# A change to a kernel

A Trainium2 kernel in raw Bass. Each change is traced through the code before it is run; then its result is given, and at the end why.

## The inputs

From the reference program:

~~~python
kernel_name = 'mk_macaron_d1_jaxref_r4_87b581'
_drawn_inputs = setup_inputs
def setup_inputs(seed: int=0):
    np.random.seed(seed)
    _w = jnp.asarray
    def _L0_attn_setup():
        import jax, jax.numpy as jnp
        import numpy as np
        EPS = 1e-15
        HEAD_DIM = 32
        PAD_VAL = 1.0
        key = jax.random.key(seed)
        k1, k2, k3, k4 = jax.random.split(key, 4)
        B, N, C = (2, 1024, 512)
        s = 1.0 / np.sqrt(C).astype(np.float32)
        x = jax.random.normal(k1, (B, N, C), jnp.float32)
        w_qkv = jax.random.normal(k2, (3 * C, C), jnp.float32) * s
        w_proj = jax.random.normal(k3, (C, C), jnp.float32) * s
        b_proj = jax.random.normal(k4, (C,), jnp.float32) * 0.01
        return {'x': x, 'w_qkv': w_qkv, 'w_proj': w_proj, 'b_proj': b_proj}
    _L0_attn_in = _L0_attn_setup()
    def _L0_ffn_setup():
        import jax, jax.numpy as jnp
        import numpy as np
        GROUP_SIZE = 64
        def ternary_quant(w_fp32, g=GROUP_SIZE):
            w = w_fp32.astype(jnp.bfloat16)
            w_g = w.reshape(-1, g)
            scale = jnp.clip(jnp.mean(jnp.abs(w_g), axis=-1, keepdims=True), 1e-08, None)
            q = jnp.clip(jnp.round(w_g / scale), -1, 1)
            w_hat = (q * scale).reshape(w.shape)
            return w + jax.lax.stop_gradient(w_hat - w)
        def rms_norm(x):
            eps = jnp.finfo(x.dtype).eps.astype(jnp.float32)
            xf = x.astype(jnp.float32)
            inv = jax.lax.rsqrt(jnp.mean(xf * xf, axis=-1, keepdims=True) + eps)
            return (xf * inv).astype(x.dtype)
        key = jax.random.key(seed)
        k1, k2, k3 = jax.random.split(key, 3)
        B, S, D = (2, 512, 512)
        H = 4 * D
        x = jax.random.normal(k1, (B, S, D), dtype=jnp.float32).astype(jnp.bfloat16)
        w_gate_up = jax.random.normal(k2, (2 * H, D), dtype=jnp.float32) * 0.02
        w_proj = jax.random.normal(k3, (D, H), dtype=jnp.float32) * 0.02
        return {'x': x, 'w_gate_up': w_gate_up, 'w_proj': w_proj}
    _L0_ffn_in = _L0_ffn_setup()
    _d = {'L0_attn_x': _L0_attn_in['x'], 'L0_attn_w_qkv': _L0_attn_in['w_qkv'], 'L0_attn_w_proj': _L0_attn_in['w_proj'], 'L0_attn_b_proj': _L0_attn_in['b_proj'], 'L0_ffn_w_gate_up': _L0_ffn_in['w_gate_up'], 'L0_ffn_w_proj': _L0_ffn_in['w_proj']}
    _x0 = _d['L0_attn_x']
    _d['L0_attn_x'] = jax.random.normal(jax.random.fold_in(jax.random.key(seed), 1), (4, 512, 512), dtype=_x0.dtype)
    del _x0
    return _d
def setup_inputs(seed=0):
    import zlib
    import numpy as np
    out = dict(_drawn_inputs(seed))
    spreads = {}
    factors = {'L0_attn_b_proj': 6.522}
    for name, (base, spread) in spreads.items():
        noise = np.random.default_rng([zlib.crc32(name.encode()), seed]).standard_normal(out[name].shape)
        drawn = base * np.exp(spread * noise) if base else spread * noise
        out[name] = jnp.asarray(drawn.astype(out[name].dtype))
    for name, factor in factors.items():
        out[name] = (out[name] * factor).astype(out[name].dtype)
    return out
~~~

## The kernel

This version passes the check below. Parts that the changes do not touch are left out, as marked.

~~~python
from contextlib import ExitStack
import concourse.bass as bass
from concourse import mybir
F32, F16, BF16 = mybir.dt.float32, mybir.dt.float16, mybir.dt.bfloat16
U16, U32 = mybir.dt.uint16, mybir.dt.uint32
ALU, ACT, AX = mybir.AluOpType, mybir.ActivationFunctionType, mybir.AxisListType
P = 128
BLOCKS, TOK, D = 4, 512, 512
HID = 2048
TILES = TOK // P
DC = D // P
HC = HID // P
# ... lines 13 to 18 left out
UNITS = 16
HEAD = 32
HPG = P // HEAD
HEADS = DC * HPG
V_W = HEAD + 1
V_TILE = HEADS * V_W
V_AT = TILES * D
Q_AT = V_AT + TILES * V_TILE
NEAR_AT = Q_AT + DC * TOK
CREDIT = 2
HALF = D // 2
FORMS = 7
WIDE = FORMS * HALF
SPAN = WIDE // 2
WEIGHT_PAIRS = 6
# ... lines 34 to 40 left out
LAYER = BLOCKS * TILES
# ... lines 42 to 47 left out
def gu_out(i):
    return -GU_OUT if TILES <= i < EARLY else GU_OUT
PAIRED = (0, 2, 1, 3)
def is_attention(m):
    return 4 <= m < 8
def place_of(m, t):
    return TILES * m + (PAIRED.index(t) if is_attention(m) else t)
# ... lines 55 to 61 stand in the diff
PARTS = (("one", 0), ("two", 0), ("four", 0), ("one", 1), ("relu22", 0), ("c12", 0), ("two", 1), ("four", 1),
         ("one", 2), ("relu22", 1), ("c12", 1), ("two", 2), ("relu11", 2), ("four", 2), ("relu22", 2), ("c12", 2),
         ("relu21", 2))
SUMMED = (("c11", 0), ("c22", 0), ("c21", 0), ("c11", 1), ("c22", 1), ("c21", 1), ("c11", 2), ("c22", 2), ("c21", 2))
def product_no(b, s, p):
    return len(PRODUCTS) * b + PRODUCTS.index((s, p)) + 1
def part_no(b, what, s):
    return len(PARTS) * b + PARTS.index((what, s)) + 1
def summed_no(b, what, s):
    return len(SUMMED) * b + SUMMED.index((what, s)) + 1
def square_no(i, q):
    return (q * EARLY + i if i < EARLY else 4 * i + q) + 1
# ... lines 74 to 80 stand in the diff
def norms(p):
    return [t for t in range(TILES) if NORM_STEP[t] == p]
def step_pairs(p, behind=0, before=None):
    first = max(0, pairs_until(p - 1) - (behind if before is None else before))
    last = max(0, pairs_until(p) - behind)
    return [divmod(j, EARLY) for j in range(first, last if p < PIECES else 4 * EARLY)]
BEHIND = {i: (i - 2,) for i in range(18, FFN_TILES)}
BEHIND.update({8: (4,), 9: (5,), 10: (6, 7), 11: (8,), 12: (9, 10), 13: (11,), 14: (12,), 15: (13,), 16: (), 17: ()})
def proj_uses():
# ... lines 90 to 97 left out
    for b in range(BLOCKS):
# ... lines 99 to 108 left out
    for t in range(TILES):
        att[BLOCKS - 1, t] = at
# ... lines 111 to 119 left out
FFN_USE, KV_USE, ATT_USE = proj_uses()
def units_summed(i, q=None):
    first, count = {8: (0, 6), 9: (6, 6), 10: (12, 4)}.get(i, (0, 0))
    cuts = [first + count * k // QH for k in range(QH + 1)]
    return range(cuts[0], cuts[QH]) if q is None else range(cuts[q], cuts[q + 1])
def pairs_cut(i):
    return range(2 * (i - 12), 2 * (i - 12) + 2) if 12 <= i < LAYER - 1 else range(0)
def pair_units(n):
    return (DC + n, 2 * DC + n) if n < DC else (n - DC + 2, n - DC)
def pair_loads(n):
    return sum(2 if k < DC else 2 * HPG for k in range(n + 1))
class Steps:
    def __init__(self, engine, sem):
        self.engine, self.sem, self.n = engine, sem, 0
    def done(self, instruction):
        instruction.then_inc(self.sem, 1)
        self.n += 1
        self.engine.wait_ge(self.sem, self.n)
def macaron_kernel(nc, x_in, w_qkv, w_proj, b_proj, w_gate_up, w_down, out):
    ctx = ExitStack()
    def sb(name, shape, dt):
# ... lines 141 to 143 left out
    def sem(name):
        return ctx.enter_context(nc.semaphore(name))
    with ctx:
        gu_w = sb("gu_w", [P, QH, 2, DC, 512], BF16)
        down_w = sb("down_w", [P, HC, D], BF16)
        xs = sb("xs", [P, BLOCKS * TILES * D], F32)
        slots = sb("slots", [P, 8 * HID], F32)
        att_w = sb("att_w", [P, 2 * DC * UNITS * P], F16)
        xT0 = sb("xT", [P, TILES, 2, DC, P], F16)
        x_buf = sb("x_buf", [P, 2 * WIDE], F32)
        silu = sb("silu", [P, 2, TOK], F32)
        o_buf = sb("o_buf", [P, 2, D], F32)
        aw = sb("aw", [P, 4 * D], F32)
        group_ones = sb("group_ones", [P, P], BF16)
        kvs = sb("kvs", [P, DC, 2 * HEAD], F32)
# ... lines 159 to 165 left out
        r_unit = sb("r_unit", [P, UNITS], F32)
# ... lines 167 to 169 left out
        mv = few[:, 11 + 3 * TILES:11 + 5 * TILES]
        gu_kept = nc.dram_tensor("gu_kept", [P, QH, 2 * DC * 512], BF16, kind="Internal").ap()
        att_f32 = gu_w[:, :, :, :, :].rearrange("p a s k f -> p (a s k f)").bitcast(F32)
        xn = x_buf[:, 0:4 * D].bitcast(F16).rearrange("p (t r n) -> p t r n", t=TILES, r=2)
        lnx = x_buf[:, 4 * D:6 * D].rearrange("p (t n) -> p t n", t=2)
        x_forms = x_buf[:, 0:WIDE]
        x_cut = x_buf[:, WIDE:2 * WIDE].bitcast(F16).rearrange("p (r n) -> p r n", r=2)
# ... lines 177 to 183 stand in the diff
        xT8 = att_w[:, 0:8 * D].rearrange("p (t r k q) -> p t r k q", t=TILES, r=2, k=DC)
        junk = o_buf[:, 0, :]
        xT1 = xs[:, 3 * TILES * D:4 * TILES * D].bitcast(F16).rearrange("p (t r k q) -> p t r k q", t=TILES, r=2, k=DC)
        aw_cut = (aw_hl[:, :, :], bias[:, :].bitcast(F16).rearrange("p (r n) -> p r n", r=2))
        def slot(i):
            return slots[:, (i % 8) * HID:(i % 8 + 1) * HID]
        def h_rows(i, q):
            return slot(i)[:, q * 512:(q + 1) * 512]
        def h_halves(i):
            rows = slot(i - 1).bitcast(F16) if i else xn[:, :, :, :].rearrange("p t r n -> p (t r n)")
            return rows.rearrange("p (r n) -> p r n", r=2)
        def h_turned(i):
            if i == 0:
                cols = att_w[:, 3 * HC * 256:4 * HC * 256]
            elif i == 1:
                cols = att_w[:, 0:HC * 256]
            else:
                cols = slot(i - 2).bitcast(F16)
            return cols.rearrange("p (r j q) -> p r j q", r=2, j=HC)
# ... lines 203 to 209 left out
            return ps[:, (j % 3 if j < 4 * EARLY else j) % 2, :]
        def silu_rows(j):
            if j < 4 * EARLY and j % 3 == 2:
                return o_buf[:, 1, :]
            return silu[:, (j % 3 if j < 4 * EARLY else j) % 2, :]
        def xT(m):
# ... lines 216 to 221 stand in the diff
                .rearrange("p (s r o k q) -> p s r o k q", s=2, r=2, o=FORMS, k=2)
        def part_rows(b, what, s):
            first = 0 if what in ("one", "four") else 1
            if (3 * b + s) % 2:
                return att_f32[:, NEAR_AT + first * TOK:NEAR_AT + (first + 1) * TOK]
            return att_w[:, 4 * FORMS * D:].bitcast(F32)[:, first * D:(first + 1) * D]
        def k_tile(t):
            return att_f32[:, t * D:(t + 1) * D]
# ... lines 230 to 233 left out
        def q_half(side, half):
            both = att_f32[:, Q_AT + 2 * side * TOK:Q_AT + 2 * (side + 1) * TOK].rearrange("p (c n) -> p c n", c=2)
            return both[:, :, half * HALF:(half + 1) * HALF]
        def near_one(h):
            if h == HPG - 1:
# ... lines 239 to 242 left out
        def out_turned(b):
            return slot(4).bitcast(F16).rearrange("p (k r n) -> p k r n", k=DC, r=2)
# ... lines 245 to 250 left out
        def region(first, dt):
            return att_w[:, first:first + 1024].bitcast(dt)
# ... lines 253 to 264 left out
        proj_ps = pb("proj_ps", [P, 2, D], F32)
# ... lines 266 to 268 left out
        x0_here = [sem(f"x0_here{t}") for t in range(TILES)]
        x_here = [sem(f"x_here{b}") for b in range(BLOCKS)]
        bias_here = sem("bias_here")
        first_here = [sem(f"first_here{p}") for p in range(PE_TURNED)]
        row_here = [sem(f"row_here{i}") for i in range(4)]
        wt_here = [sem(f"wt_here{i}") for i in range(3)]
        xT_here = [sem(f"xT_here{t}") for t in range(TILES)]
        hT_here = [sem(f"hT_here{r}") for r in range(2)]
        aw_here = [sem(f"aw_here{i}") for i in range(2)]
        raw_here = sem("raw_here")
        pairT_here = sem("pairT_here")
        projT_here = [sem(f"projT_here{i}") for i in range(2)]
        formT_here = [sem(f"formT_here{i}") for i in range(2)]
        gu_saved = sem("gu_saved")
        gu_back = [sem(f"gu_back{q}") for q in range(QH)]
        out_stored = sem("out_stored")
        consts = sem("consts")
        blocks_set = sem("blocks_set")
        ident_zero = sem("ident_zero")
# ... lines 288 to 324 left out
        wsum_done = sem("wsum_done")
        whigh_done = sem("whigh_done")
        wlow_done = sem("wlow_done")
# ... lines 328 to 350 left out
        qkv_v = w_qkv.rearrange("(u q) d -> u q d", q=P)
        q_v = w_qkv[0:D].rearrange("(h u e) d -> u h e d", h=HPG, u=DC)
        proj_v = w_proj.rearrange("(u q) d -> u q d", q=P)
        def x_tile(b, t):
            return xs[:, TILES * D * b + t * D:TILES * D * b + (t + 1) * D]
        def weights_place(p):
            if p < GU_PIECES:
                place = gu_w[:, p // DC, :, :, (p % DC) * P:(p % DC + 1) * P]
                return place, lambda w: w.rearrange("p (s k m) -> p s k m", s=2, k=DC)
# ... lines 360 to 366 left out
        def wait_sign(engine, p):
            by_act = sum(act_signs(k) for k in range(p + 1))
# ... lines 369 to 374 left out
        def _(sp):
            def load_x(b):
                sp.dma_start(xs[:, TILES * D * b:TILES * D * (b + 1)].rearrange("p (t d) -> p t d", t=TILES),
# ... lines 378 to 385 left out
            def turn_x(m, t):
# ... lines 387 to 390 left out
                elif m == 8:
                    sp.wait_ge(prod_done, product_no(BLOCKS - 1, 1, 4))
                elif m == 9:
                    sp.wait_ge(proj_done, ATT_USE[BLOCKS - 1, TILES - 1] + 1)
# ... lines 395 to 398 left out
            def turn_forms(m, s):
                b = m - 4
                n = 2 * b + s
                if b == 0:
                    sp.wait_ge(proj_done, FFN_USE[12 + s] + 1)
                elif b == 1:
                    for r in range(2):
                        sp.wait_ge(hT_here[r], 16 * LAYER)
                else:
                    sp.wait_ge(prod_done, product_no(b - 2, 2, 4))
                for r, done in enumerate((xhigh_done, xlow_done)):
                    sp.wait_ge(done, 2 * n + 2)
                    sp.dma_start_transpose(x_turned(b)[:, s, r, :, :, :].rearrange("p o k q -> p (o k) q"),
                                           x_cut[:, r, :]).then_inc(formT_here[s], 16)
            def turn_h(i):
# ... lines 414 to 422 left out
                    sp.wait_ge(wq_done, PIECES - 2)
                if i == 1:
                    sp.wait_ge(wq_done, PIECES)
                if i == LAYER:
                    sp.wait_ge(proj_done, ATT_USE[BLOCKS - 1, TILES - 1] + 1)
                for r, done in enumerate((hi_done, lo_done)):
# ... lines 429 to 440 stand in the diff
                    else:
                        sp.dma_start(rows, qkv_v[u]).then_inc(raw_here, 16)
            def turn_pair(n):
                if n >= DC:
# ... lines 445 to 450 stand in the diff
            def load_unit(u):
                if u < 14:
                    sp.wait_ge(wlow_done, 2 * WEIGHT_PAIRS)
                sp.dma_start(aw_raw[:, u % 2, :], proj_v[u - 12]).then_inc(aw_here[u % 2], 16)
            def turn_unit(u):
                sp.wait_ge(up_done, pair(LAYER - 1, 3) + 1)
# ... lines 457 to 471 left out
            for p in range(PE_TURNED, PIECES):
                for t in range(TILES):
                    if TURN_X1[t] == p:
# ... lines 475 to 484 left out
            turn_h(3)
            turn_x(2, 1)
            turn_h(4)
            turn_x(2, 2)
            turn_h(5)
            turn_x(2, 3)
# ... lines 491 to 512 stand in the diff
            for u in (12, 13):
                turn_unit(u)
                load_unit(u + 2)
            turn_h(LAYER - 1)
            for u in (14, 15):
                turn_unit(u)
            for k in range(2):
                sp.wait_ge(projT_here[k], 32)
            sp.dma_start(bias[:, :], b_proj.rearrange("(o n) -> o n", o=1).broadcast_to([P, D])).then_inc(bias_here, 16)
            for m in range(5, 8):
                for s in range(2):
                    turn_forms(m, s)
# ... lines 525 to 536 left out
            for s in range(2):
                cols = slice(256 * s, 256 * s + 256)
                sp.wait_ge(proj_used, FFN_USE[FFN_TILES - 1] + 1 + s + CREDIT)
                sp.dma_start(out_v[BLOCKS - 1, TILES - 1][:, cols], x_tile(BLOCKS - 1, TILES - 1)[:, cols])\
# ... lines 541 to 543 left out
        def _(pool):
# ... lines 545 to 557 left out
            def load_piece(p):
                if p >= PE_TURNED + 4:
                    pool.wait_ge(wt_here[(p - 4) % 3], 16 * ((p - 4 - PE_TURNED) // 3 + 1))
                rows, src = w_row[p % 4], piece_source(p)
                if p < GU_PIECES:
                    rows = rows.rearrange("p (s d) -> p s d", s=2)
                nc.gpsimd.dma_start(rows, src).then_inc(row_here[p % 4], 16)
# ... lines 565 to 607 left out
            pool.wait_ge(proj_done, KV_USE[BLOCKS - 1] + 1)
            bring_weights(0)
            bring_weights(1)
            pool.wait_ge(num_done, HPG * BLOCKS)
            pool.wait_ge(rden_done, HPG * BLOCKS)
# ... lines 613 to 619 left out
        def _(act):
            act.sem_inc(gate_used, CREDIT)
            def x_high(m, t):
# ... lines 623 to 626 left out
                if m == 8:
                    for s in range(2):
                        act.wait_ge(formT_here[s], 32 * BLOCKS)
# ... lines 630 to 632 left out
                if m == 1:
                    act.wait_ge(rs_done, TILES + t + 1)
                    nc.scalar.activation(xn[:, t, 0, :], lnx[:, t % 2, :], ACT.Copy, scale=rs[:, t:t + 1])\
                      .then_inc(xhi_done, 1)
                else:
                    nc.scalar.activation(xn[:, t, 0, :], lnx[:, t % 2, :], ACT.Copy).then_inc(xhi_done, 1)
            def centred(t):
                act.wait_ge(ve_done, TILES + t + 1)
                act.wait_ge(xn_done, TILES + t - 1)
                nc.scalar.activation(lnx[:, t % 2, :], x_tile(1, t), ACT.Identity, scale=-1.0,
                                     bias=mv[:, 2 * t:2 * t + 1]).then_inc(lnx_done, 1)
            def silu_gate(i, q):
# ... lines 645 to 647 left out
                nc.scalar.activation(silu_rows(j), bank(gate_ps, j), ACT.Silu, scale=gu_out(i))\
# ... lines 649 to 658 left out
            def h_high(i, q):
# ... lines 660 to 666 left out
                nc.scalar.activation(h_halves(i)[:, 0, q * 512:(q + 1) * 512], h_rows(i, q), ACT.Copy,
                                     scale=inv[:, i % 8:i % 8 + 1]).then_inc(hi_done, 1)
# ... lines 669 to 697 left out
            def group_means(p):
                if p < PIECES:
# ... lines 700 to 702 left out
                    nc.scalar.activation(w_scale[p % 3], sum_ps[:, :], ACT.Copy, scale=1.0 / 64).then_inc(s_done, 1)
# ... lines 704 to 744 left out
            for n, (q, i) in enumerate(step_pairs(PIECES, 1)):
# ... lines 746 to 752 left out
            for u in range(2):
                nc.scalar.dma_start(aw_raw[:, u, :], qkv_v[u]).then_inc(aw_here[u], 16)
# ... lines 755 to 759 left out
            def unit_high(u):
# ... lines 761 to 763 left out
                nc.scalar.activation(aw_cut[u % 2][:, 0, :], aw_raw[:, u % 2, :], ACT.Copy, scale=r_unit[:, u:u + 1])\
                  .then_inc(awhi_done, 1)
            def pair_high(n):
                act.wait_ge(wsum_done, DC * (n + 1))
                if n == 0:
                    act.wait_ge(scales_done, 1)
                    act.wait_ge(proj_done, FFN_USE[8] + 1)
                elif n == 2:
# ... lines 772 to 780 stand in the diff
                if n:
                    act.wait_ge(xlow_done, 2 * n)
                else:
                    for t in range(TILES):
                        act.wait_ge(xT_here[t], 16 * 4)
                for k, t in enumerate((s + 2, s)):
                    act.wait_ge(shift_done, place_of(m - 4, 0) + PAIRED.index(t) + 1)
                    nc.scalar.activation(x_forms[:, k * D:(k + 1) * D], x_tile(m % 4, t), ACT.Identity,
                                         scale=rs[:, t:t + 1], bias=shift[:, t:t + 1]).then_inc(spread_done, 1)
            def forms_high(m, s, half):
                n = 2 * (m - 4) + s
                cols = slice(half * SPAN, half * SPAN + SPAN)
# ... lines 793 to 795 left out
                nc.scalar.activation(x_cut[:, 0, cols], x_forms[:, cols], ACT.Copy).then_inc(xhigh_done, 1)
            def load_unit(u):
                if u >= 2:
                    act.wait_ge(abs_done, u - 1)
                src = qkv_v[u] if u < 12 else proj_v[u - 12]
                nc.scalar.dma_start(aw_raw[:, u % 2, :], src).then_inc(aw_here[u % 2], 16)
            def row_sum(u):
                act.wait_ge(aw_here[u % 2], 16 * (u // 2 + 1))
                if 0 < u < UNITS - 1:
                    load_unit(u + 1)
# ... lines 806 to 809 left out
            def ffn_tile(i, m):
                for q in range(QH):
# ... lines 812 to 824 left out
                    if (i, q) in ((13, 2), (15, 2)):
                        for half in range(2):
                            forms_high(4, i // 15, half)
# ... lines 828 to 831 left out
            def part(b, what, s):
                g = 3 * b + s
                if what == "one":
                    act.wait_ge(prod_done, product_no(b, s, 1))
                    if g >= 2:
                        act.wait_ge(summed_done, summed_no((g - 2) // 3, "c22", (g - 2) % 3))
                    if g % 2:
                        act.wait_ge(gu_saved, 16 * QH)
                        if b:
                            act.wait_ge(rden_done, HPG * b)
                elif what == "two":
                    act.wait_ge(prod_done, product_no(b, s, 6))
                    if g >= 2:
                        act.wait_ge(summed_done, summed_no((g - 2) // 3, "c21", (g - 2) % 3))
                else:
                    act.wait_ge(prod_done, product_no(b, s, 5))
                    act.wait_ge(summed_done, summed_no(b, "c11", s))
                nc.scalar.activation(part_rows(b, what, s), gathered(s, "y"), ACT.Copy, scale=QKV_OUT)\
                  .then_inc(part_done, 1)
            def positive_12(b, s):
# ... lines 852 to 854 left out
                if s < 2:
                    rows, sums = k_tile(s), gathered(s, "y")
                else:
                    rows, sums = q_half(1, 0), gathered(s, "y").rearrange("p (c n) -> p c n", c=2)
                nc.scalar.activation(rows, sums, ACT.Relu, scale=QKV_OUT).then_inc(part_done, 1)
            def positive(b, what, s):
                act.wait_ge(summed_done, summed_no(b, "c" + what, s))
                rows = k_tile(s + 2) if s < 2 else q_half(int(what[1]) - 1, int(what[0]) - 1)
                nc.scalar.activation(rows, rows, ACT.Relu).then_inc(part_done, 1)
            def log_den(b, h):
                act.wait_ge(den_done, HPG * b + h + 1)
                nc.scalar.activation(inverse_den(h), quarter(h), ACT.Ln, bias=den_eps[:, 0:1]).then_inc(log_done, 1)
            def guess_inverse(b, h):
                act.wait_ge(log_done, HPG * b + h + 1)
                nc.scalar.activation(inverse_den(h), inverse_den(h), ACT.Exp, scale=-1.0).then_inc(guess_done, 1)
            def output_high(b, h):
                act.wait_ge(num_used, HPG * b + h + 1)
                if h == 0:
                    act.wait_ge(proj_done, (ATT_USE[b - 1, TILES - 1] if b else FFN_USE[14]) + 1)
                nc.scalar.activation(out_turned(b)[:, h, 0, :], o_buf[:, h % 2, :], ACT.Copy).then_inc(ohi_done, 1)
# ... lines 875 to 879 left out
            def ahead(b, s, what):
                if b < BLOCKS - 1:
                    if what == "spread":
                        spread(5 + b, s)
                    else:
                        for half in range(2):
                            forms_high(5 + b, s, half)
                else:
                    for t in (2 * s, 2 * s + 1):
# ... lines 889 to 899 stand in the diff
                positive(b, "22", 0)
                positive_12(b, 0)
                if b == 0:
                    unit_high(14)
                    unit_high(15)
                ahead(b, 0, "spread")
                part(b, "two", 1)
                part(b, "four", 1)
                ahead(b, 0, "forms")
                part(b, "one", 2)
# ... lines 910 to 912 left out
                part(b, "two", 2)
                positive(b, "11", 2)
                part(b, "four", 2)
# ... lines 916 to 919 left out
                for h in range(HPG):
                    log_den(b, h)
                for h in range(HPG):
                    guess_inverse(b, h)
            nc.scalar.activation(ssq[:, 0, 0:1], neg_half[:, :], ACT.Silu)
            for h in range(HPG):
                output_high(BLOCKS - 1, h)
# ... lines 927 to 931 left out
        def _(dve):
# ... lines 933 to 951 left out
            def ln_apply(m, t):
# ... lines 953 to 956 left out
                if m == 8:
                    for s in range(2):
                        dve.wait_ge(formT_here[s], 32 * BLOCKS)
                nc.vector.tensor_scalar(lnx[:, t % 2, :], x_tile(m % 4, t), mv[:, 2 * t:2 * t + 1], rs[:, t:t + 1],
                                        ALU.subtract, ALU.mult).then_inc(lnx_done, 1)
            def x_low(m, t):
                dve.wait_ge(xhi_done, TILES * ffn_block(m) + t + 1)
                if m == 1:
                    nc.vector.scalar_tensor_tensor(out=xn[:, t, 1, :], in0=lnx[:, t % 2, :], scalar=rs[:, t:t + 1],
                                                   in1=xn[:, t, 0, :], op0=ALU.mult, op1=ALU.subtract)\
                      .then_inc(xn_done, 1)
                    return
                nc.vector.tensor_tensor(xn[:, t, 1, :], lnx[:, t % 2, :], xn[:, t, 0, :], ALU.subtract)\
                  .then_inc(xn_done, 1)
            def hidden(i, q):
# ... lines 972 to 974 left out
                if i in (14, 15) and q == 0:
                    dve.wait_ge(pairT_here, 64 if i == 14 else 32 * WEIGHT_PAIRS)
# ... lines 977 to 985 left out
            def h_low(i, q):
                dve.wait_ge(hi_done, 4 * i + q + 1)
                nc.vector.scalar_tensor_tensor(out=h_halves(i)[:, 1, q * 512:(q + 1) * 512], in0=h_rows(i, q),
                                               scalar=inv[:, i % 8:i % 8 + 1],
                                               in1=h_halves(i)[:, 0, q * 512:(q + 1) * 512], op0=ALU.mult,
                                               op1=ALU.subtract).then_inc(lo_done, 1)
            def ffn_out(i):
                use = FFN_USE[i]
                tile = x_tile(i // TILES % BLOCKS, i % TILES)
# ... lines 995 to 997 left out
            def ffn_out_last():
                use, tile = FFN_USE[FFN_TILES - 1], x_tile(BLOCKS - 1, TILES - 1)
                for s in range(2):
                    cols = slice(256 * s, 256 * s + 256)
                    dve.wait_ge(proj_done, use + 1 + s)
                    nc.vector.scalar_tensor_tensor(out=tile[:, cols], in0=last_half(s), scalar=FFN_OUT,
                                                   in1=tile[:, cols], op0=ALU.mult, op1=ALU.add).then_inc(proj_used, 1)
            def att_out(b, t):
                use = ATT_USE[b, t]
                tile = x_tile(b, t)
                dve.wait_ge(proj_done, use + 1)
                nc.vector.scalar_tensor_tensor(out=tile, in0=proj_ps[:, use % 2, :], scalar=y_scale[:, 0:1], in1=tile,
                                               op0=ALU.mult, op1=ALU.add).then_inc(proj_used, 1)
                dve.wait_ge(proj_used, use + 1 + CREDIT)
                nc.vector.tensor_tensor(tile, tile, bias[:, :], ALU.add).then_inc(xb_done, 1)
# ... lines 1013 to 1016 left out
            def difference(p):
                dve.wait_ge(clip_done, p + 1)
                nc.vector.tensor_tensor(w_scale[p % 3], w_scale[p % 3], w_size[p % 4], ALU.subtract)\
# ... lines 1020 to 1092 left out
            for n, (q, i) in enumerate(step_pairs(PIECES, 1)):
# ... lines 1094 to 1118 left out
            def attention_scales():
# ... lines 1120 to 1125 left out
                nc.vector.tensor_scalar(r_unit[:, 0:12], grec[:, 0:1].broadcast_to([P, 12]), WA, None, ALU.mult)
                nc.vector.tensor_scalar(r_unit[:, 12:16], grec[:, 1:2].broadcast_to([P, 4]), WA, None, ALU.mult)
# ... lines 1128 to 1136 left out
            def quarter_of(forms, k):
                return forms[:, k * HALF:(k + 1) * HALF]
            def forms_sums(m, s):
                n = 2 * (m - 4) + s
                dve.wait_ge(spread_done, 2 * n + 2)
                for k, (a, c, to, op) in enumerate(((0, 1, 4, ALU.add), (2, 0, 0, ALU.subtract),
                                                    (4, 2, 5, ALU.subtract), (3, 5, 6, ALU.subtract))):
                    if k >= 2:
                        dve.wait_ge(xsum_done, 4 * n + k)
                    nc.vector.tensor_tensor(quarter_of(x_forms, to), quarter_of(x_forms, a), quarter_of(x_forms, c), op)\
                      .then_inc(xsum_done, 1)
            def forms_low(m, s, half):
                n = 2 * (m - 4) + s
                cols = slice(half * SPAN, half * SPAN + SPAN)
                dve.wait_ge(xhigh_done, 2 * n + half + 1)
                nc.vector.tensor_tensor(x_cut[:, 1, cols], x_forms[:, cols], x_cut[:, 0, cols], ALU.subtract)\
# ... lines 1153 to 1168 stand in the diff
                dve.wait_ge(awhi_done, u - 11)
                nc.vector.scalar_tensor_tensor(out=aw_cut[u % 2][:, 1, :], in0=aw_raw[:, u % 2, :],
                                               scalar=r_unit[:, u:u + 1], in1=aw_cut[u % 2][:, 0, :],
                                               op0=ALU.mult, op1=ALU.subtract).then_inc(awlo_done, 1)
            def attention_ahead(i, q):
                if (i, q) == (12, 0):
                    attention_scales()
# ... lines 1176 to 1187 left out
                if (i, q) in ((13, 3), (15, 3)):
                    for half in range(2):
                        forms_low(4, i // 15, half)
                if i == LAYER - 1 and 1 <= q < 3:
                    unit_low(11 + q)
            def ffn_tile(i, m):
                for q in range(QH):
                    hidden(i, q)
                    if q == 0 and m is not None:
                        ln_stats(m, i % TILES)
                    if i > EARLY and i != LAYER:
                        h_low(i - 1, q)
                    if q == 1 and m is not None:
                        ln_apply(m, i % TILES)
# ... lines 1202 to 1208 stand in the diff
                        attention_ahead(i, q)
                mean_squares(i)
                for k in BEHIND[i]:
                    ffn_out(k)
            for i in range(EARLY, LAYER):
                ffn_tile(i, 3 if i < 12 else None)
                if i == 10:
                    largest_row_sums()
            def output_low(b, h):
                dve.wait_ge(ohi_done, HPG * b + h + 1)
                nc.vector.tensor_tensor(out_turned(b)[:, h, 1, :], o_buf[:, h % 2, :], out_turned(b)[:, h, 0, :],
                                        ALU.subtract).then_inc(olo_done, 1)
            def check_guess(b, h):
                dve.wait_ge(guess_done, HPG * b + h + 1)
                nc.vector.scalar_tensor_tensor(out=near_one(h), in0=quarter(h), scalar=den_eps[:, 0:1],
                                               in1=inverse_den(h), op0=ALU.add, op1=ALU.mult).then_inc(check_done, 1)
            def mend_guess(b, h):
                dve.wait_ge(check_done, HPG * b + h + 1)
                nc.vector.scalar_tensor_tensor(out=inverse_den(h), in0=near_one(h), scalar=2.0, in1=inverse_den(h),
                                               op0=ALU.subtract, op1=ALU.mult).then_inc(rden_done, 1)
            def output(b, h):
                dve.wait_ge(num_done, HPG * b + h + 1)
                dve.wait_ge(rden_done, HPG * b + h + 1)
                if b or h >= 2:
                    dve.wait_ge(olo_done, HPG * b + max(h - 1, 0))
                nc.vector.tensor_tensor(o_buf[:, h % 2, :], quarter(h), inverse_den(h), ALU.mult).then_inc(num_used, 1)
            def inverses(b):
                for h in range(HPG):
                    check_guess(b, h)
                for h in range(HPG):
                    mend_guess(b, h)
            def by_heads(rows):
                return rows.rearrange("p (h m) -> p h m", h=HEADS)
            def summed(b, what, s):
                product, held, where = {"c11": (2, "one", "x"), "c22": (7, "four", "v"), "c21": (4, "two", "v")}[what]
# ... lines 1244 to 1247 left out
                sums, rest = gathered(s, where), part_rows(b, held, s)
                if s == 2:
                    out_rows = q_half(int(what[2]) - 1, int(what[1]) - 1)
                    sums, rest = (rows.rearrange("p (c n) -> p c n", c=2) for rows in (sums, rest))
                elif what == "c22":
                    out_rows = k_tile(s + 2)
                else:
                    out_rows = v_tile(s + 2 * (what == "c21"))[:, :, 0:HEAD]
                    sums, rest = by_heads(sums), by_heads(rest)
                nc.vector.scalar_tensor_tensor(out=out_rows, in0=sums, scalar=QKV_OUT, in1=rest, op0=ALU.mult,
                                               op1=ALU.add).then_inc(summed_done, 1)
            def spread_kvs(b):
                bank_kv = proj_ps[:, KV_USE[b] % 2, 0:DC * V_W].rearrange("p (c m) -> p c m", c=DC)
                dve.wait_ge(proj_done, KV_USE[b] + 1)
                nc.vector.tensor_scalar(kvs[:, :, 0:HEAD], bank_kv[:, :, 0:HEAD], -1.0, None, ALU.mult)
                nc.vector.tensor_copy(kvs[:, :, HEAD:], bank_kv[:, :, HEAD:V_W].broadcast_to([P, DC, HEAD]))\
                  .then_inc(proj_used, 1)
            def stats_ahead(b, s):
                if b < BLOCKS - 1:
# ... lines 1267 to 1271 left out
            def shift_ahead(b, s):
                if b < BLOCKS - 1:
# ... lines 1274 to 1278 left out
            def sums_ahead(b, s):
                if b < BLOCKS - 1:
                    forms_sums(5 + b, s)
            def low_ahead(b, s, half):
                if b < BLOCKS - 1:
                    forms_low(5 + b, s, half)
                else:
                    x_low(8, 2 * s + half)
            for b in range(BLOCKS):
# ... lines 1288 to 1301 left out
                else:
                    for t in range(TILES):
                        nc.vector.memset(v_tile(t)[:, :, HEAD:V_W], 1.0).then_inc(ones_placed, 1)
                    h_low(LAYER - 1, 2)
                    h_low(LAYER - 1, 3)
                summed(b, "c22", 0)
                stats_ahead(b, 0)
                shift_ahead(b, 0)
# ... lines 1310 to 1316 stand in the diff
                sums_ahead(b, 0)
                stats_ahead(b, 1)
                summed(b, "c22", 1)
                low_ahead(b, 0, 0)
                low_ahead(b, 0, 1)
# ... lines 1322 to 1329 stand in the diff
                low_ahead(b, 1, 0)
                summed(b, "c21", 2)
                low_ahead(b, 1, 1)
                if b == 1:
                    dve.wait_ge(bias_here, 16)
                if b:
                    att_out(b - 1, 0)
                else:
# ... lines 1338 to 1347 stand in the diff
                    ffn_out(15)
            output(BLOCKS - 1, 0)
            output(BLOCKS - 1, 1)
            output_low(BLOCKS - 1, 0)
            output(BLOCKS - 1, 2)
            output_low(BLOCKS - 1, 1)
# ... lines 1354 to 1360 stand in the diff
                h_low(FFN_TILES - 1, q)
            ffn_out(FFN_TILES - 2)
            ffn_out_last()
        @block.tensor
        def _(pe):
            def group_sums(p):
                if p < PIECES:
# ... lines 1368 to 1370 left out
                    for half in range(2):
                        mm = nc.tensor.matmul(sum_ps[:, 512 * half:512 * half + 512], group_ones[:, :],
                                              w_size[p % 4][:, 512 * half:512 * half + 512], start=True, stop=True)
                    mm.then_inc(sums_done, 1)
            def gate_up(i, q, first=0, width=512):
# ... lines 1376 to 1381 left out
                for ps, done, used, side in ((gate_ps, gate_done, gate_used, 0), (up_ps, up_done, up_used, 1)):
                    pe.wait_ge(used, bank_free(j))
                    for k in range(DC):
                        for r in range(2):
                            mm = nc.tensor.matmul(bank(ps, j)[:, first:first + width], xT(m)[:, t, r, k, :],
                                                  gu_w[:, q, side, k, first:first + width], start=(k + r == 0),
                                                  stop=(k == DC - 1 and r == 1))
# ... lines 1389 to 1413 left out
            def project_attention(b, t):
                use = ATT_USE[b, t]
                pe.wait_ge(proj_used, use + 1)
                pe.wait_ge(olo_done, HPG * (b + 1))
                for k in range(2):
                    pe.wait_ge(projT_here[k], 32)
                terms = [(k, r, s) for k in range(DC) for r, s in ((0, 0), (0, 1), (1, 0))]
                for m, (k, r, s) in enumerate(terms):
# ... lines 1422 to 1424 left out
            def by_queries(b, first, done):
                for c in range(DC):
                    for h in range(HPG):
                        rows = slice(h * HEAD, h * HEAD + HEAD)
                        mm = nc.tensor.matmul(quarter(h)[c * HEAD:c * HEAD + HEAD, :], kvs[rows, c, first:first + HEAD],
                                              q_chunk(c)[rows, :], start=True, stop=True)
                        if c == DC - 1:
                            mm.then_inc(done, 1)
            def sums_by_queries(b):
                pe.wait_ge(proj_used, KV_USE[b] + 1 + CREDIT)
                pe.wait_ge(part_done, part_no(b, "relu21", 2))
                by_queries(b, HEAD, den_done)
            def values_by_queries(b):
                pe.wait_ge(check_done, HPG * (b + 1))
                by_queries(b, 0, num_done)
            def turn_first(p):
# ... lines 1441 to 1443 left out
                for s in range(2):
                    for k in range(DC):
# ... lines 1446 to 1469 left out
            for p in range(4, PIECES + 1):
# ... lines 1471 to 1473 left out
                for n, (i, q) in enumerate(pairs):
# ... lines 1475 to 1489 left out
            def product(b, s, p):
                where = GATHERED[p]
                if s < 2 and p == 1:
                    pe.wait_ge(formT_here[s], 32 * (b + 1))
                    pe.wait_ge(pairT_here, 32 * DC)
                elif p == 1:
                    pe.wait_ge(pairT_here, 32 * WEIGHT_PAIRS)
                if p in (1, 2, 7):
# ... lines 1498 to 1510 left out
                    else:
                        pe.wait_ge(num_used, HPG * (b - 1) + (1 if s == 0 else {1: 3, 2: 2, 7: 4}[p]))
                elif p == 4:
                    pe.wait_ge(summed_done, summed_no(b, "c22", s))
                else:
                    pe.wait_ge(part_done, part_no(b, {6: "one", 5: "two", 3: "four"}[p], s))
                o, w = FORM_X[p], FORM_W[p]
                terms = [(k, r, v) for k in range(2) for r, v in ((0, 0), (0, 1), (1, 0))]
                for c in range(2 if s == 2 else 1):
                    for m, (k, r, v) in enumerate(terms):
# ... lines 1521 to 1524 left out
                        else:
                            mm = nc.tensor.matmul(gathered(s, where)[:, c * HALF:(c + 1) * HALF]
# ... lines 1527 to 1530 left out
            def keys_values(b):
# ... lines 1532 to 1535 left out
                for c in range(DC):
                    for t in range(TILES):
                        for h in range(HPG):
                            at = HPG * h + c
                            mm = nc.tensor.matmul(proj_ps[h * HEAD:h * HEAD + HEAD, KV_USE[b] % 2, c * V_W:c * V_W + V_W],
                                                  k_tile(t)[:, at * HEAD:at * HEAD + HEAD], v_tile(t)[:, at, :],
                                                  start=(t == 0), stop=(t == TILES - 1))
                mm.then_inc(proj_done, 1)
            for b in range(BLOCKS):
# ... lines 1545 to 1559 left out
            for i in range(LAYER, FFN_TILES):
                pe.wait_ge(xT_here[i % TILES], 16 * (i // TILES + 1))
                for q in range(QH):
                    if i == LAYER and q in (1, 2):
                        pe.wait_ge(num_used, HPG * (BLOCKS - 1) + 2 * q)
                    gate_up(i, q)
                    if i == LAYER and q == 1:
                        for t in range(TILES):
                            project_attention(BLOCKS - 1, t)
# ... lines 1569 to 1573 left out
def kernel(**inputs):
# ... lines 1575 to 1584 left out
    out = nc.dram_tensor("out_0_dram", (BLOCKS, TOK, D), _mybir.dt.float32, kind="ExternalOutput").ap()
# ... lines 1586 to 1588 left out
~~~

## The check

Each version is built for the chip and then run in the instruction-level simulator with its race detector on. The run must end, and the outputs must be finite and agree with the reference within bounds. A version can fail by a data race, a semaphore race, a deadlock, NaN or inf, wrong values, a read of memory that it has not written, or a refusal by the build. The simulator fills memory that was never written with NaN and refuses most reads of bytes that still belong to an earlier tile.

## Change 1, to the kernel above

~~~diff
--- before.py
+++ after.py
@@ -55,7 +55,7 @@
 def ffn_block(m):
     return m if m < 4 else m - 4
 FORM_X = {1: 2, 2: 3, 3: 6, 4: 1, 5: 4, 6: 5, 7: 0}
-FORM_W = {1: 2, 2: 3, 3: 1, 4: 6, 5: 4, 6: 5, 7: 0}
+FORM_W = {1: 1, 2: 2, 3: 0, 4: 6, 5: 3, 6: 4, 7: 5}
 GATHERED = {1: "y", 6: "y", 5: "y", 3: "y", 2: "x", 7: "v", 4: "v"}
 PRODUCTS = ((0, 1), (0, 2), (0, 6), (0, 7), (0, 5), (1, 1), (0, 3), (0, 4), (1, 2), (1, 6), (1, 7), (1, 5), (2, 1),
             (1, 3), (1, 4), (2, 2), (2, 6), (2, 7), (2, 5), (2, 3), (2, 4))
@@ -74,7 +74,7 @@
 def pairs_until(p):
     return ((2, 4, 6, 7))[p - 4] if 4 <= p < 8 else 0 if p < 4 else 8 + 5 * (p - 7) // 4 if p < PIECES else 4 * EARLY
 NORM_STEP = 4,4,5,5
-TURN_X1 = (9, 9, 10, 11)
+TURN_X1 = (9, 9, 10, 10)
 FINAL_SOONER = (4, 7)
 def act_signs(p):
     return p < PE_TURNED
@@ -177,7 +177,7 @@
         aw_raw = aw[:, 0:2 * D].rearrange("p (t n) -> p t n", t=2)
         aw_hl = aw[:, 2 * D:3 * D].bitcast(F16).rearrange("p (r n) -> p r n", r=2)
         bias = aw[:, 3 * D:4 * D]
-        w_forms = aw[:, 0:WIDE]
+        w_sums = aw[:, 2 * D:4 * D]
         kv_w = att_w[:, 0:4 * FORMS * D].rearrange("p (r o k n) -> p r o k n", r=2, o=FORMS, k=2)
         q_w = slots[:, 0:2 * WIDE].bitcast(F16).rearrange("p (c r o k n) -> p c r o k n", c=2, r=2, o=FORMS, k=2)
         proj_w = xT0[:, :, :, :, :].rearrange("p t r k q -> p (t r k q)").rearrange("p (r k n) -> p r k n", r=2, k=DC)
@@ -216,6 +216,8 @@
             return xT1 if m == 1 else xT8 if m == 8 else xT0
         def w_cut(n):
             return slot(6 if n < 2 else 7).bitcast(F16)[:, 0:2 * WIDE].rearrange("p (r n) -> p r n", r=2)
+        def pair_raw(n):
+            return aw[:, 0:2 * D] if n % 2 else att_w[:, 4 * FORMS * D:].bitcast(F32)
         def x_turned(b):
             at = (6 if b % 2 else 2) * HID
             return slots[:, at:at + 2 * WIDE].bitcast(F16)\
@@ -429,12 +431,13 @@
                     sp.wait_ge(done, 4 * i + 4)
                     sp.dma_start_transpose(h_turned(i)[:, r, :, :], h_halves(i)[:, r, :]).then_inc(hT_here[r], 16)
             def load_pair(n):
-                if n:
-                    sp.wait_ge(wlow_done, 2 * n)
+                if n >= 2:
+                    sp.wait_ge(wsum_done, DC * (n - 1))
+                    sp.wait_ge(wlow_done, 2 * (n - 2) + 1)
                 else:
                     sp.wait_ge(abs_done, UNITS)
                 for side, u in enumerate(pair_units(n)):
-                    rows = w_forms[:, side * D:(side + 1) * D]
+                    rows = pair_raw(n)[:, side * D:(side + 1) * D]
                     if u < DC:
                         for h in range(HPG):
                             sp.dma_start(rows[h * HEAD:h * HEAD + HEAD, :], q_v[u, h]).then_inc(raw_here, 16)
@@ -445,6 +448,8 @@
                     sp.wait_ge(proj_done, FFN_USE[n + 6] + 1)
                 for r, done in enumerate((whigh_done, wlow_done)):
                     sp.wait_ge(done, 2 * n + 2)
+                    if r and n + 2 < WEIGHT_PAIRS:
+                        load_pair(n + 2)
                     place = kv_w[:, r, :, :, n * P:(n + 1) * P] if n < DC else q_w[:, n - DC, r, :, :, :]
                     sp.dma_start_transpose(place.rearrange("p o k m -> p (o k) m"), w_cut(n)[:, r, :])\
                       .then_inc(pairT_here, 16)
@@ -491,22 +496,20 @@
             turn_h(6)
             turn_h(7)
             for i in range(EARLY, LAYER):
-                if i == 12:
-                    load_pair(0)
+                if i == LAYER - 1:
+                    turn_forms(4, 0)
                 for n in pairs_cut(i)[:1]:
                     turn_pair(n)
-                    load_pair(n + 1)
-                if i == LAYER - 1:
-                    turn_forms(4, 0)
                 if i > EARLY:
                     turn_h(i - 1)
                 for n in pairs_cut(i)[1:]:
                     turn_pair(n)
-                    if n + 1 < WEIGHT_PAIRS:
-                        load_pair(n + 1)
-                    else:
-                        load_unit(12)
-                        load_unit(13)
+                if i == 11:
+                    load_pair(0)
+                    load_pair(1)
+                if i == LAYER - 2:
+                    load_unit(12)
+                    load_unit(13)
                 if i < 12:
                     turn_x(i // TILES + 1, i % TILES)
             turn_forms(4, 1)
@@ -772,9 +775,8 @@
                     act.wait_ge(proj_done, FFN_USE[9] + 1)
                 else:
                     act.wait_ge(pairT_here, 32 * n)
-                for half in range(2):
-                    cols = slice(half * SPAN, half * SPAN + SPAN)
-                    nc.scalar.activation(w_cut(n)[:, 0, cols], w_forms[:, cols], ACT.Copy, scale=r_unit[:, 0:1])\
+                for rows, cols in ((pair_raw(n)[:, HALF:], slice(0, 3 * HALF)), (w_sums, slice(3 * HALF, WIDE))):
+                    nc.scalar.activation(w_cut(n)[:, 0, cols], rows, ACT.Copy, scale=r_unit[:, 0:1])\
                       .then_inc(whigh_done, 1)
             def spread(m, s):
                 n = 2 * (m - 4) + s
@@ -889,11 +891,11 @@
                         if what == "forms":
                             x_high(8, t)
             for b in range(BLOCKS):
+                part(b, "one", 0)
                 earlier_high(b, 0)
-                part(b, "one", 0)
                 earlier_high(b, 1)
+                part(b, "two", 0)
                 earlier_high(b, 2)
-                part(b, "two", 0)
                 earlier_high(b, 3)
                 part(b, "four", 0)
                 part(b, "one", 1)
@@ -1153,16 +1155,20 @@
                   .then_inc(xlow_done, 1)
             def pair_sums(n):
                 dve.wait_ge(raw_here, 16 * pair_loads(n))
-                for k, (a, c, to) in enumerate(((0, 2, 4), (1, 0, 0), (1, 4, 5), (3, 5, 6))):
+                if n:
+                    dve.wait_ge(wlow_done, 2 * n)
+                raw, sums = pair_raw(n), w_sums
+                b12, b22, b11, b21 = (quarter_of(raw, k) for k in range(4))
+                t1, t2, t3, t4 = (quarter_of(sums, k) for k in range(4))
+                for k, (out_cols, left, right) in enumerate(((t1, b12, b11), (t3, b22, b12), (t2, b22, t1), (t4, b21, t2))):
                     if k >= 2:
                         dve.wait_ge(wsum_done, 4 * n + (1, 3)[k - 2])
-                    nc.vector.tensor_tensor(quarter_of(w_forms, to), quarter_of(w_forms, a), quarter_of(w_forms, c),
-                                            ALU.subtract).then_inc(wsum_done, 1)
+                    nc.vector.tensor_tensor(out_cols, left, right, ALU.subtract).then_inc(wsum_done, 1)
             def pair_low(n):
-                for half in range(2):
-                    cols = slice(half * SPAN, half * SPAN + SPAN)
+                for half, (rows, cols) in enumerate(((pair_raw(n)[:, HALF:], slice(0, 3 * HALF)),
+                                                     (w_sums, slice(3 * HALF, WIDE)))):
                     dve.wait_ge(whigh_done, 2 * n + half + 1)
-                    nc.vector.scalar_tensor_tensor(out=w_cut(n)[:, 1, cols], in0=w_forms[:, cols],
+                    nc.vector.scalar_tensor_tensor(out=w_cut(n)[:, 1, cols], in0=rows,
                                                    scalar=r_unit[:, 0:1], in1=w_cut(n)[:, 0, cols], op0=ALU.mult,
                                                    op1=ALU.subtract).then_inc(wlow_done, 1)
             def unit_low(u):
@@ -1202,7 +1208,6 @@
                     if q == 2 and m is not None:
                         x_low(m, i % TILES)
                     if i == LAYER and q == 1:
-                        att_out(BLOCKS - 2, 3)
                         for t in range(TILES):
                             att_out(BLOCKS - 1, t)
                     if 12 <= i < LAYER:
@@ -1310,7 +1315,7 @@
                 summed(b, "c21", 0)
                 summed(b, "c11", 1)
                 if b >= 2:
-                    att_out(b - 2, 2)
+                    att_out(b - 2, 3)
                 if b == 0:
                     unit_low(14)
                     unit_low(15)
@@ -1322,8 +1327,6 @@
                 shift_ahead(b, 1)
                 summed(b, "c21", 1)
                 summed(b, "c11", 2)
-                if b >= 2:
-                    att_out(b - 2, 3)
                 sums_ahead(b, 1)
                 summed(b, "c22", 2)
                 spread_kvs(b)
@@ -1338,10 +1341,12 @@
                     for k in range(2):
                         dve.wait_ge(projT_here[k], 32)
                     ffn_out(14)
+                if b:
+                    att_out(b - 1, 1)
                 for h in range(HPG):
                     check_guess(b, h)
                 if b:
-                    att_out(b - 1, 1)
+                    att_out(b - 1, 2)
                 for h in range(HPG):
                     mend_guess(b, h)
                 if b == 0:
@@ -1354,7 +1359,7 @@
             output(BLOCKS - 1, 3)
             output_low(BLOCKS - 1, 2)
             output_low(BLOCKS - 1, 3)
-            att_out(BLOCKS - 2, 2)
+            att_out(BLOCKS - 2, 3)
             for i in range(LAYER, FFN_TILES):
                 ffn_tile(i, (i - LAYER) // TILES + 9 if i < LAYER + 3 * TILES else None)
             for q in range(QH):
~~~

### Trace

1. The diff, in its order.
   - `FORM_W` remaps the weight forms; `TURN_X1` moves x tile (1,3) from step 11 to step 10.
   - `w_forms = aw[:, 0:WIDE]` becomes `w_sums = aw[:, 2*D:4*D]`. New `pair_raw(n)`: odd n in `aw[:, 0:2*D]`, even n in the tail of `att_w`.
   - `load_pair` has new waits and a new destination. It is called at i == 11 for pairs 0 and 1, and from `turn_pair(n)` for n+2; semaphore `raw_here`.
   - `turn_forms(4, 0)` and `load_unit(12/13)` move on the SP queue.
   - `pair_high`, `pair_sums` and `pair_low` use the new places; semaphores `wsum_done`, `whigh_done`, `wlow_done`.
   - ACT order of `part` and `earlier_high` changes; DVE order of `att_out` changes (`proj_ps`, `proj_used`).

2. Do the forms still match? Raw quarters are b12, b22, b11, b21. The cut takes `pair_raw(n)[:, HALF:]`, giving forms 0=b22, 1=b11, 2=b21, then sums 3=t1, 4=t2, 5=t3, 6=t4. The old layout held 0=t3, 1=b22, 2=b11, 3=b21, 4=t1, 5=t2, 6=t4. Products map old to new: p1 b11 2→1, p2 b21 3→2, p3 b22 1→0, p4 t4 6→6, p5 t1 4→3, p6 t2 5→4, p7 t3 0→5. The new `FORM_W` says exactly that. Signs also match: t1=b12-b11, t3=b22-b12, t2=b22-t1, t4=b21-t2.

3. Sizes. HALF=256, WIDE=1792. The first cut is 768 columns against 768 raw; the second is 1024 against `w_sums` 1024. `att_w` has 2*4*16*128=16384 F16 columns; the tail from 14336 is 2048 F16, or 1024 F32 = 2*D. All operands are SBUF F32 or F16 on ACT and DVE, starting on 4-byte boundaries.

4. Is the `att_w` tail free at the i=11 load? `h_turned(0)` covers 12288:16384, but its down projection lies far behind tile 8 (`BEHIND[8]` is already tile 4). `load_pair(0)` waits `abs_done` 16, and the units of tile 10, (12, 4), are summed after gates of tiles 8 and 9. `kv_w` stops at 14336 and `xT8` at 4096. The next printed user is `part_rows` for even g. ACT writes that after `pair_high(5)`, which waited `pairT_here` 160, hence pair 4's transposes and `wlow_done` 10. That closes the reuse.

5. Are raw buffers reused safely? `load_pair(2)` waits `wsum_done` 4, so b12 and the other sum inputs of pair 0 are read, and `wlow_done` 1, so `pair_low(0)` half 0 is done, itself behind `whigh_done` 1. Half 1 reads only `w_sums`. For the last, `load_pair(5)` waits `wsum_done` 16 and `wlow_done` 7, covering pair 3. `w_sums` is rewritten by `pair_sums(n)` after `wlow_done` 2n. Sound. `load_unit(12)` waits `wlow_done` 12 before writing `aw_raw`, and `unit_high(12)` comes after it, so `aw_hl` and `bias` are free too.

6. Does `raw_here` still identify its loads? `pair_loads`: n=0 gives 2 DMAs, n=1 gives 4, n=2 gives 6, n=3 gives 8, n=4 gives 16, n=5 gives 24. `pair_sums(0)` waits 32, `pair_sums(1)` waits 64. In the old order `load_pair(1)` stood behind `wlow_done` 2, which follows `pair_sums(0)` and its wait of 32, so only pair 0's increments could meet it.

7. In the new order SP runs `load_pair(0)`, `load_pair(1)` back to back at i == 11. Both have n < 2, so both wait only `abs_done` 16. Four DMAs, two into the `att_w` tail and two into `aw[:, 0:2*D]`, are in flight, each adding 16 to the one `raw_here`. The DVE wait for 32 can be met by, for instance, 12 engine increments from pair 1 and 20 from pair 0. Could same-queue order save it? The Trainium skill (DMA page) states that completion is not FIFO per issuing engine, and that two DMAs in flight sharing one semaphore let a wait pass before the first has landed; it asks for one semaphore per in-flight slot. Nothing else stands between SP's two calls, and `pair_sums(0)` has no other wait on the load (`if n:` skips the new one).

8. The middle trips repeat it. `load_pair(2)` goes out inside `turn_pair(0)`, after `wlow_done` 2; no wait there concerns pair 1's landing, while `pair_sums(1)` waits `raw_here` 64. Pair 2's two DMAs can stand in for pair 1's. For n=4, the 8 DMAs of pair 4 can be in flight beside pair 3's, whose wait is 128. The only last trip that is safe by total is pair 5: 384 is the full count.

9. Does the kernel share a counter like this elsewhere, so that the simulator must accept it? `aw_here` is split by u % 2, `row_here` by p % 4, `wt_here` by 3, `x0_here` and `xT_here` by tile. `pairT_here` is shared, but `pair_high(3)` waits 96, and pairs 4 and 5 wait 128 and 160 before their transposes can start, so the printed waits of 128 and 192 are not ambiguous. `raw_here` has no such guard now.

10. `att_out` order: increments of `proj_used` ran (b-1,0), (b-1,1), (b-1,2), (b-1,3), kv(b+1). The new placement gives the same sequence, with (2,2) in block 3 and (2,3) after the loop. Numbers agree with `ATT_USE`. Whether PE issues project (b-1,2) early enough for DVE to wait on it before `mend_guess` rests on lines 1545 to 1559, left out.

11. Queue moves. `load_pair` at i == 11 precedes `turn_x(3, 3)`, but abs sums belong to tiles 8 to 10, whose inputs and `turn_h` calls are already issued; no cycle. `turn_forms(4, 0)` before `turn_h(14)` needs tile 12's projection, whose `turn_h(12)` went out at i=13. `TURN_X1` and the waits inside `turn_x(1, 3)` are partly left out. ACT doing `part(b,"one",0)` first waits on product (b,0,1), which does not visibly need `earlier_high`.

12. Weighing: the arithmetic, sizes and buffer reuse hold. The certain defect is the shared `raw_here`: the wait for 32 can be met by pair 1's increments on any schedule where both loads are issued, which SP's order makes unconditional. Its data consequence, an unordered read of pair 0's raw rows, stems from the same wait. A hang through unseen PE lines is only possible. The forecast is a semaphore race at `raw_here`.

Verdict before the run: it fails with a semaphore race (chance of passing: 9 in 100).

### Result

The version failed with a semaphore race.

~~~text
SemaphoreRace: DVE (I-3410) waits for semaphore $130 raw_here >= 32, which can be met by SP (I-237) (incremented it to 16), SP (I-238) (incremented it to 32) and also by SP (I-240) (incremented it to 48), SP (I-241) (incremented it to 64): on hardware the wait may pass after either.
~~~

## Trying a fix

Steps 7 and 8 found it: I-237 and I-238 take `raw_here` to 32 as pair 0's two loads, I-240 and I-241 to 64 as pair 1's, all against the DVE wait in `pair_sums(0)`. A repair needs a count per raw buffer, in the loads, the wait and `pair_loads`.

~~~diff
--- before.py
+++ after.py
@@ -128,5 +128,5 @@
     return (DC + n, 2 * DC + n) if n < DC else (n - DC + 2, n - DC)
 def pair_loads(n):
-    return sum(2 if k < DC else 2 * HPG for k in range(n + 1))
+    return sum(2 if k < DC else 2 * HPG for k in range(n % 2, n + 1, 2))
 class Steps:
     def __init__(self, engine, sem):
@@ -278,5 +278,5 @@
         hT_here = [sem(f"hT_here{r}") for r in range(2)]
         aw_here = [sem(f"aw_here{i}") for i in range(2)]
-        raw_here = sem("raw_here")
+        raw_here = [sem(f"raw_here{i}") for i in range(2)]
         pairT_here = sem("pairT_here")
         projT_here = [sem(f"projT_here{i}") for i in range(2)]
@@ -441,7 +441,7 @@
                     if u < DC:
                         for h in range(HPG):
-                            sp.dma_start(rows[h * HEAD:h * HEAD + HEAD, :], q_v[u, h]).then_inc(raw_here, 16)
+                            sp.dma_start(rows[h * HEAD:h * HEAD + HEAD, :], q_v[u, h]).then_inc(raw_here[n % 2], 16)
                     else:
-                        sp.dma_start(rows, qkv_v[u]).then_inc(raw_here, 16)
+                        sp.dma_start(rows, qkv_v[u]).then_inc(raw_here[n % 2], 16)
             def turn_pair(n):
                 if n >= DC:
@@ -1155,5 +1155,5 @@
                   .then_inc(xlow_done, 1)
             def pair_sums(n):
-                dve.wait_ge(raw_here, 16 * pair_loads(n))
+                dve.wait_ge(raw_here[n % 2], 16 * pair_loads(n))
                 if n:
                     dve.wait_ge(wlow_done, 2 * n)
~~~

Each semaphore now waits for 32, 64 and 192. The next load on it, pair n+2, stands behind `wsum_done` at 4(n+1), which `pair_sums(n)` reaches only after its own wait, so no later increment can be counted early. One more semaphore is needed. The remaining risk is a hidden second fault: the moved `att_out(b - 1, 2)` and the new ACT order depend on PE lines left out. Chance of passing: 80 in 100.

The patched version passed the check.

The pass confirms that the shared count was the fault and that no second one stood behind it in this check; the patched version was not run on a chip. The patch cures the fault and keeps both loads in flight at `if i == 11:`. "A repair needs a count per raw buffer" is too strong: one semaphore would also do if every `load_pair(n)` from n = 1 on first waited until `pair_sums(n - 1)` had passed its wait, but that gives up the overlap. A wait ahead of `load_pair(1)` alone would leave the later pairs of step 8 open. The printed lines show no other place to mend.

## Why change 1 failed

The rule comes from the Trainium skill's DMA page: completion is not FIFO per issuing engine, so two loads in flight on one semaphore can meet each other's wait. Before the change, `load_pair(n)` for n >= 1 stood behind `sp.wait_ge(wlow_done, 2 * n)`, which follows the wait in `pair_sums(n - 1)`.

On a chip. The outputs could be wrong: DVE could subtract rows of pair 0 not yet landed. Not run on a chip.

The trace in hindsight. The forecast was right. Step 7 decided it: two loads in flight, one counter, a wait for 32 and no other wait on the load; step 6 supplied the counts.

Step 1 is wrong that `turn_forms(4, 0)` and `load_unit(12/13)` move on the SP queue, and step 11 treats the first as a queue move. `pairs_cut(15)` is empty, so `turn_forms(4, 0)` stood directly before `turn_h(14)` in the old order too, and both orders issue the two unit loads right after `turn_pair(5)`. Only the text of those calls moved; the pair loads did change place.

Steps 10 and 11 rested partly on left-out lines about PE order and `turn_x`. The patched version passed with those lines unchanged, which settles the doubts about a hang there for this check.

To carry over. When a change lets a second DMA load be issued with no order after the wait of the first one's consumer or after the increments which that wait counts, check whether both add to the same semaphore. If they do, give each buffer in flight its own count, let the wait name the total of both, or restore the order.
